# A change to a kernel

A Trainium2 kernel in raw Bass. Each change is traced through the code before it is run; then its result is given, and at the end why.

## The inputs

From the reference program:

~~~python
kernel_name = 'mk_flamingo_gated_d2_seqx_r8_a7bb2d'
~~~

The reference program's inputs, by name, type and shape:

~~~text
x: float32 [64, 64, 256]
ctx_2048: float32 [64, 64, 256]
g_xattn: float32 [2]
g_ffn: float32 [2]
L0_xattn_q_w: float32 [256, 2048]
L0_xattn_q_b: float32 [2048]
L0_xattn_k_w: float32 [256, 2048]
L0_xattn_k_b: float32 [2048]
L0_xattn_v_w: float32 [256, 2048]
L0_xattn_v_b: float32 [2048]
L0_xattn_ki_w: float32 [256, 2048]
L0_xattn_ki_b: float32 [2048]
L0_xattn_vi_w: float32 [256, 2048]
L0_xattn_vi_b: float32 [2048]
L0_xattn_o_w: float32 [2048, 256]
L0_xattn_o_b: float32 [256]
L0_xattn_nq_s: float32 [2048]
L0_xattn_nkt_s: float32 [2048]
L0_xattn_nki_s: float32 [2048]
L0_ffn_W: float32 [256, 256]
L0_ffn_b: float32 [256]
L0_ffn_lora_A: float32 [8, 16, 256]
L0_ffn_lora_B: float32 [8, 256, 16]
L0_ffn_gate_w: float32 [8, 256]
L0_ffn_gate_b: float32 [8]
L1_ffn_A: float32 [8, 64, 256]
L1_ffn_Bw: float32 [8, 256, 64]
L1_ffn_Wg: float32 [8, 256]
~~~

## The kernel

This version passes the check below. Parts that the changes do not touch are left out, as marked.

~~~python
from contextlib import ExitStack
import concourse.bass as bass
from concourse import mybir
F32 = mybir.dt.float32
F32R = mybir.dt.float32r
I32 = mybir.dt.int32
ALU = mybir.AluOpType
ACT = mybir.ActivationFunctionType
AXX = mybir.AxisListType.X
P = 128
BATCH, SEQ, D = 64, 64, 256
H, HD = 16, 128
INNER = H * HD
PAIRS = H // 2
DC = D // P
NT = 4
GT = NT * P
NG = BATCH * SEQ // GT
E0, R0 = 8, 16
E1, R1 = 8, 64
# ... lines 21 to 23 left out
B_NT = 2 * NT
# ... lines 25 to 30 left out
class Signal:
    def __init__(self, sem, per):
        self.sem, self.per = sem, per
    def count(self, g, i):
        return g * self.per + (i + 1)
    def wait(self, eng, g, i):
        if not isinstance(g, int) or self.count(g, i) > 0:
            eng.wait_ge(self.sem, self.count(g, i))
class Chain:
    def __init__(self, eng, sem):
        self.eng, self.sem, self.base, self.n = eng, sem, 0, 0
# ... lines 42 to 46 left out
    def wait(self):
        self.eng.wait_ge(self.sem, self.base + self.n)
    def link(self, ins):
        self.mark(ins)
        self.wait()
def rsqrt_guess(dve, chain, y, t, v):
    chain.link(dve.tensor_scalar(t.bitcast(I32), v.bitcast(I32), 1, None, ALU.logical_shift_right))
    chain.link(dve.tensor_scalar(y.bitcast(I32), t.bitcast(I32), -1.0, float(RSQRT_SEED), ALU.mult, ALU.add))
def rsqrt_newton(dve, chain, y, t, v, steps):
    for _ in range(steps):
        chain.link(dve.tensor_tensor(t, y, y, ALU.mult))
        chain.link(dve.scalar_tensor_tensor(out=t, in0=t, scalar=-0.5, in1=v, op0=ALU.mult, op1=ALU.mult))
        chain.link(dve.scalar_tensor_tensor(out=y, in0=t, scalar=1.5, in1=y, op0=ALU.add, op1=ALU.mult))
def moments(dve, chain, moment, var_eps, stats):
    for t in range(NT):
        chain.mark(dve.bn_aggr(moment[:, t, :], stats[:, t, :]))
    chain.wait()
    chain.link(dve.tensor_scalar(var_eps, moment[:, :, 1], LN_EPS, None, ALU.add))
def is_body(b, n):
    return isinstance(b, int) and b == n
# ... lines 67 to 70 left out
                       pattern=[[-1, P]], channel_multiplier=1).then_inc(sem, 1)
IDENT_READY = 2
# ... lines 73 to 79 stand in the diff
    for n, (a, b) in enumerate(((0, 0), (0, 1), (1, 0))):
        last = pe.matmul(out, lhs[a], rhs[b], start=start and n == 0, stop=stop and n == 2, **kw)
    return last
def layers(nc, stack, x, ctx, g_xattn, g_ffn, q_w, q_b, ki_w, ki_b, vi_w, vi_b, o_w, o_b, nq_s, nki_s,
           lora_w, b0, lora_a, lora_b, gate_w, gate_b, exp_a, exp_b, wg1, out, v_dram, o_dram, c_dram):
    x_t = x.rearrange("b s d -> (b s) d").rearrange("(g t p) d -> g p t d", g=NG, p=P)
    c_t = ctx.rearrange("b s d -> (b s) d").rearrange("(g t p) d -> g p t d", g=NG, p=P)
    c_pairs = ctx.rearrange("(g q t b) s d -> t q g b s d", g=NG, q=2, t=2)
    out_t = out.rearrange("b s d -> (b s) d").rearrange("(g t p) d -> g p t d", g=NG, p=P)
    def sb(name, shape, dt=F32):
        return stack.enter_context(nc.sbuf_tensor(name, shape, dt))
# ... lines 91 to 105 left out
    qscale = sb("qscale", [P, H])
# ... lines 107 to 110 left out
    w_hi = {n: sb(f"{n}_hi", [P, DC, INNER], F32R) for n in "qk"}
    w_lo = {n: sb(f"{n}_lo", [P, DC, INNER], F32R) for n in "qk"}
# ... lines 113 to 116 left out
    xs = sb("xs", [P, DC, GT])
    cs = sb("cs", [P, DC, GT])
# ... lines 119 to 124 left out
    nt_t = sb("nt_t", [P, NT])
    sums = sb("sums", [P, 2 * NT])
# ... lines 127 to 134 stand in the diff
    xt_hi, xt_lo = both("xt", [P, DC, GT])
# ... lines 136 to 144 stand in the diff
    ao_hi, ao_lo = both("ao", [P, GT])
    with ExitStack() as early:
# ... lines 147 to 154 left out
    g1t = both("g1t", [P, DC, E1])
# ... lines 156 to 158 left out
    with ExitStack() as early:
# ... lines 160 to 163 left out
        raw_b1 = early.enter_context(nc.sbuf_tensor("raw_b1", [P, 2, E1, R1], F32))
# ... lines 165 to 169 left out
    x2t = both("x2t", [P, DC, GT])
# ... lines 171 to 173 left out
    ct = sb("ctf", [P, DC, GT])
    with ExitStack() as early:
        xa = early.enter_context(nc.sbuf_tensor("xa", [P, NT, C0 + E0], F32))
        xg = early.enter_context(nc.sbuf_tensor("xg", [P, NT, C0], F32))
        xgt = (early.enter_context(nc.sbuf_tensor("xgt_hi", [P, GT], F32R)),
               early.enter_context(nc.sbuf_tensor("xgt_lo", [P, GT], F32R)))
# ... lines 180 to 182 left out
    th = sb("th", [P, B_NT, DC, D])
# ... lines 184 to 196 left out
    gates = sb("gates", [P, NT, E0])
    csum = sb("csum", [P, NT])
# ... lines 199 to 205 stand in the diff
    s_ones = sem("s_ones")
    s_vec = sem("s_vec")
# ... lines 208 to 218 left out
    s_chain = sem("s_chain")
# ... lines 220 to 242 left out
    gr_read = signal("gr_read", 2 * NT)
# ... lines 244 to 250 left out
    qk_full = signal("qk_full", H)
    l_ready = signal("l_ready", H)
    e_ready = signal("e_ready", H)
    p_ready = signal("p_ready", H)
    pt_full = signal("pt_full", H)
    pt_ready = [signal(f"pt_ready{i}", H) for i in range(2)]
    pv_full = signal("pv_full", H)
    ao_hi_ready = signal("ao_hi_ready", H)
    ao_ready = signal("ao_ready", H)
# ... lines 260 to 309 left out
    CHOICE = [*(("xt3", j, "T", xt3_ready) for j in range(2)), ("gt", 0, "T", gt_ready), ("lg", 0, "T", lg1_read)]
# ... lines 311 to 313 left out
    SIDE = [*CHOICE, *EXPERTS, *MIXTURE,
            *(("tr", t, "N", tr_read) for t in range(NT)), ("xg", 0, "S", xgt_ready),
            *(("lora", j, "S", x2_ready) for j in range(2)), *(("gr", n, "N", gr_read) for n in range(2 * NT)),
            *CONTEXT, ("rk", 0, "N", rr_ready), *(("late", u, "W", late_lo) for u in range(7))]
    GROUP = {"N": 1, "S": -1, "T": -2, "W": 0}
    def parts_of(b):
        if 1 < b < NG - 1:
            return "TSN"
        return {-1: "N", 0: "NW", 1: "SN", NG - 1: "TS"}.get(b, "")
    HOME, count = {}, 0
    newest = [None] * 8
    FIRST = [*((("tr", t, "N", tr_read), 6 + t % 2) for t in range(NT)),
             *((("gr", n, "N", gr_read), (6, 7, 0, 1, 4, 5, 6, 7)[n]) for n in range(2 * NT)),
             (("rk", 0, "N", rr_ready), 6)]
    for (name, i, _, read), bank in FIRST:
        HOME[name, i, 0] = banks[bank], newest[bank]
        newest[bank] = read, 0, i
    for b in range(NG):
        for name, i, part, read in SIDE:
            if part in parts_of(b):
                bank = 6 + count % 2
                HOME[name, i, b + GROUP[part]] = banks[bank], newest[bank]
                newest[bank], count = (read, b + GROUP[part], i), count + 1
# ... lines 337 to 343 stand in the diff
           (LAST, [("lora", j, "S", x2_ready) for j in range(2)], (6, 7)), (LAST, [("xg", 0, "S", xgt_ready)], (0,)),
           (LAST, CONTEXT, (1, 0, 6, 7, 2, 3, 4, 5, 1, 0)), (NEXT, [("y", j, "T", y_ready) for j in range(2)], (6, 7)),
# ... lines 346 to 348 left out
    for g, uses, where in END:
        for (name, i, _, read), bank in zip(uses, where):
            HOME[name, i, g] = banks[bank], newest[bank]
            newest[bank] = (read, g, i)
# ... lines 353 to 356 left out
    def chosen(g, t):
        return v_sb[:, t // 2, 2 * (t % 2):2 * (t % 2) + 2, :].rearrange("p a n -> p (a n)") if g >= NEXT else hm[:, t % 2, :]
    def turned_rows(g, t):
        if g >= NEXT:
            return [v["q"][:, 0, t * C1:(t + 1) * C1].rearrange("p (k n) -> p k n", k=CT1) for v in (w_hi, w_lo)]
        return [v[:, t % 2, :, :] for v in hmt]
    def token_major(bank):
        return bank[:, :].rearrange("p (t c n) -> p t c n", t=2, c=DC)
    def feature_major(buf, i):
        return buf[:, :, 2 * i * P:2 * (i + 1) * P].rearrange("p c (t n) -> p t c n", t=2)
    def live(b, h):
        return 0 <= b - (h < 0) < NG
    late_uses = [
        ([(raw_w0[:, o, c * P:(c + 1) * P], P, c * D + o * P) for c in range(DC) for o in range(2)],
         [(c * D, D, [t[:, c, C0 + E0:M0] for t in m0t]) for c in range(DC)]),
        ([(raw_a0[:, c * P:(c + 1) * P], P, c * C0) for c in range(DC)]
# ... lines 373 to 375 left out
         + [(DC * C0 + DC * E0, DC * E1, [t[:, :, :].rearrange("p c e -> p (c e)") for t in g1t])]),
# ... lines 377 to 387 left out
    GRAM_AT = {(9, "d"): 0, (9, "e"): 1, (10, "b"): 2, (10, "d"): 3}
    AFF_AT = {(11, "b"): 0, (11, "d"): 1, (12, "b"): 2, (12, "d"): 3}
# ... lines 390 to 396 stand in the diff
        return [b - 2] if "T" in parts_of(b) and CHOICE_AT.get(name) == (h + H, p) else []
    LATE_AT = {(14, "c"): 0, (14, "d"): 1, (14, "e"): 2, (15, "a"): 3, (15, "b"): 4, (15, "c"): 5, (15, "d"): 6}
# ... lines 399 to 401 left out
        return v.rearrange("p (q t b n) -> p q b t n", q=2, t=2, b=2)
    def keys(t, b):
# ... lines 404 to 412 stand in the diff
        return pt[t * SEQ:(t + 1) * SEQ, :, :, t * SEQ:(t + 1) * SEQ]
    block = stack.enter_context(nc.Block())
    @block.sync
    def _(sp):
        def view(t, g):
            return t[g] if isinstance(g, int) else t[bass.ds(g, 1)].rearrange("g p t d -> p (g t) d")
        def load_inputs(g):
            gr_read.wait(sp, g - 1, 2 * NT - 1)
            sp.dma_start(xin[:, :, :], view(x_t, g)).then_inc(xin_in.sem, 16)
            for t in range(2):
                for q in range(2):
                    part = c_pairs[t, q]
                    part = part[g:g + 1] if isinstance(g, int) else part[bass.ds(g, 1)]
                    sp.dma_start(cin[t * SEQ:(t + 1) * SEQ, 2 * q:2 * q + 2, :],
# ... lines 427 to 440 left out
        def fetch_outputs(b, p):
            sp.wait_ge(o_full.sem, o_full.count(b, 2 * p - 3))
            if is_body(b, 1):
# ... lines 444 to 475 left out
        def load_residual(g):
            x2_ready.wait(sp, g - 1, 1)
# ... lines 478 to 543 left out
        out_sent.wait(sp, LAST, 31)
# ... lines 545 to 590 left out
    def _(act):
        def high_part(i):
# ... lines 593 to 596 left out
            act.activation(w_hi[n][:, c, :], raw[i][:, :], ACT.Copy).then_inc(s_whi, 1)
# ... lines 598 to 611 left out
        def normalise(g):
            act.wait_ge(scales_ready.sem, scales_ready.count(g, 0))
            for t in range(NT):
                last = act.activation(xin[:, t, :], xin[:, t, :], ACT.Identity, scale=rstd[:, t:t + 1],
                                      bias=shift[:, t:t + 1])
            last.then_inc(xn_ready.sem, 1)
        def transposed(g, t):
            act.wait_ge(tr_full.sem, tr_full.count(g, t))
            if t == 0:
                cs_kept.wait(act, g - 1, 15)
# ... lines 622 to 625 left out
        def split_context(g):
            act.wait_ge(tr_read.sem, tr_read.count(g, NT - 1))
            pj_full.wait(act, g - 1, 3 * (H - 1) + 1)
            act.activation(ct_hi[:, :, :], cs[:, :, :], ACT.Copy).then_inc(split_hi.sem, 1)
        def split_tokens(g):
            pj_full.wait(act, g - 1, 3 * (H - 1) + 2)
            act.activation(xt_hi[:, :, :], xs[:, :, :], ACT.Copy).then_inc(split_hi.sem, 1)
        def attn_hi(g, h):
            act.wait_ge(pv_full.sem, pv_full.count(g, h))
            act.activation(attention_parts(g, h)[0][:, :], attention_bank(g, h)[:, :], ACT.Identity,
                           bias=vecs[:, 4 * H + h % H:4 * H + h % H + 1]).then_inc(ao_hi_ready.sem, 1)
# ... lines 637 to 647 stand in the diff
            bank = pj_ps[(3 * h + j) % 2]
            if j == 0:
                act.activation(k_sb[:, h % 2, :], bank[:, :], ACT.Identity,
                               bias=vecs[:, 3 * H + h:3 * H + h + 1]).then_inc(pj_read.sem, 1)
            elif j == 1:
                t = 2 * (h % 2)
# ... lines 654 to 660 stand in the diff
            for t in tiles:
                last = act.activation(xn[:, t, :], src[:, t, :], ACT.Identity, scale=rstd2[:, t:t + 1],
                                      bias=shift2[:, t:t + 1])
# ... lines 664 to 670 left out
        def gate_exp(s):
            act.wait_ge(gap_ready.sem, gap_ready.count(s, 0))
            act.activation(gexp[:, :], best[:, :], ACT.Exp).then_inc(gexp_ready.sem, 1)
# ... lines 674 to 676 left out
        def affinity(s, j):
            act.wait_ge(aff_full.sem, aff_full.count(s, j))
            act.activation(th[:, j, :, :].rearrange("p c d -> p (c d)"), bank_of("aff", j, s)[:, :], ACT.Tanh,
                           scale=0.5 * float(SEQ) ** -0.5).then_inc(th_ready.sem, 1)
        def turned_gates(s):
            act.wait_ge(gt_full.sem, gt_full.count(s, 0))
            act.activation(gt[:, :], bank_of("gt", 0, s)[0:E1, :], ACT.Copy).then_inc(gt_ready.sem, 1)
        def expert_exp(s):
            act.wait_ge(lg1_ready.sem, lg1_ready.count(s, 0))
            act.activation(ex1[:, :, :], lg1[:, :, :], ACT.Exp).then_inc(ex1_ready.sem, 1)
# ... lines 687 to 695 left out
        def choice_share(b, h, p):
            for e in choice_at(b, h, p, "xn3"):
                later_normalise(e, 2, x2, xn3_ready)
            for j in range(2):
                for e in choice_at(b, h, p, ("xt3", j)):
                    turned(e, "xt3", j, xt3_full, x2t[0], xt3_hi_ready)
# ... lines 702 to 705 left out
        def share(b, h, p):
            n, s, e, parts, at = b + 1, b - 1, b - 2, parts_of(b), (h, p)
            choice_share(b, h, p)
            if "T" in parts:
                if at == (3, "c"):
                    expert_high(e, 0)
                if at == (3, "d"):
                    expert_high(e, 1)
                if at == (4, "d"):
                    expert_high(e, 2)
                if at == (4, "e"):
                    expert_high(e, 3)
            if "S" in parts:
                if at == (5, "e"):
                    later_normalise(s, 0, xres, xn1_ready)
                if at == (6, "c"):
                    turned(s, "xt1", 0, xt1_full, x2t[0], xt1_hi_ready)
                if at == (6, "d"):
                    turned(s, "xt1", 1, xt1_full, x2t[0], xt1_hi_ready)
                if at in ROWS_AT:
                    mixture_rows(s, ROWS_AT[at])
                if at == (8, "a"):
                    gate_exp(s)
                if at == (8, "e"):
                    gated_high(s)
                if at == (10, "d"):
                    later_normalise(s, 1, x2, xn2_ready)
                if at in AFF_AT:
                    affinity(s, 2 * AFF_AT[at])
                    affinity(s, 2 * AFF_AT[at] + 1)
            if "N" in parts:
                if at == (6, "e"):
                    normalise(n)
                if at in TURN_AT:
                    transposed(n, TURN_AT[at])
            if "W" in parts:
                if p == "a" and h % 2 == 0 and 2 <= h // 2 + 1 < PAIRS:
                    value_high(h // 2 + 1)
                if p == "c" and h % 2:
                    output_high((h - 1) // 2)
                if at in LATE_AT:
# ... lines 747 to 752 stand in the diff
            if main:
# ... lines 754 to 772 stand in the diff
            for j in range(2):
                turned(LAST, "xt1", j, xt1_full, x2t[0], xt1_hi_ready)
            for t in range(NT):
                mixture_rows(LAST, t)
            for t in range(NT):
                expert_high(NEXT, t)
# ... lines 779 to 784 left out
            for j in range(2):
                turned(LAST, "xt3", j, xt3_full, x2t[0], xt3_hi_ready)
            turned_gates(LAST)
# ... lines 788 to 800 left out
        split_tokens(0)
# ... lines 802 to 811 left out
        for b in range(2, NG - 1):
            for h in range(H):
# ... lines 814 to 826 stand in the diff
        use = [0]
        def prep_bank():
# ... lines 829 to 855 left out
        def take(name, j, g):
            bank, before = HOME[name, j, g]
            if before is not None:
                read, group, i = before
                read.wait(pe, group, i)
            return bank
        def transposes(b, t):
            g, dst = b + 1, take("tr", t, b + 1)
            if t == 0:
                pe.wait_ge(xn_ready.sem, xn_ready.count(g, 0))
                pe.wait_ge(cin_in.sem, cin_in.count(g, 63))
                split_lo.wait(pe, g - 1, 1)
# ... lines 868 to 885 left out
                      start=True, stop=True).then_inc(rk_full.sem, 1)
        def prob_transpose(g, h):
# ... lines 888 to 895 stand in the diff
                                    prob[:, 2 * q:2 * q + 2, :].rearrange("p t l -> p (t l)"), ident[:, :])
            last.then_inc(pt_full.sem, 1)
        def attend(g, h):
# ... lines 899 to 904 left out
                    last = pe.matmul(dst[:, q, i], v_sb[:, (h // 2) % 2, 2 * q + i, (h % 2) * HD:(h % 2 + 1) * HD],
                                     pt[:, q, i, :], start=True, stop=True)
# ... lines 907 to 918 stand in the diff
            if is_body(g, 1 if h < 0 else 0):
                pe.wait_ge(s_olo, p + 1)
            else:
                pe.wait_ge(so_in[p % 2].sem, so_in[p % 2].count(g - 1, 16 * (h // 4) + 15))
            pe.wait_ge(ao_ready.sem, ao_ready.count(g, h))
            hi, lo = attention_parts(g, h)
            for t in range(NT):
                if h == 0 and t % 2 == 0:
                    x1_ready.wait(pe, g - 1, t // 2)
                s = slice(t * P, (t + 1) * P)
                last = three(pe, o_ps[t // 2][:, (t % 2) * D:(t % 2 + 1) * D], (hi[:, s], lo[:, s]),
                             (so[:, p % 2, 0, h % 2, :], so[:, p % 2, 1, h % 2, :]),
                             start=h % H == 0 and t % 2 == 0, stop=h % H == H - 1, skip_group_check=True)
            last.then_inc(o_full.sem, 1)
        def bank_for(g, u):
            pj_read.wait(pe, g, u - 2)
            return pj_ps[u % 2]
        def values(g, h):
            b, p = bank_for(g, 3 * h + 1), h // 2
            if is_body(g, 0):
                pe.wait_ge(s_vlo, p + 1)
            else:
                pe.wait_ge(sv_in[p % 2].sem, sv_in[p % 2].count(g - 1, 16 * (p // 2) + 15))
            for i in range(2):
                u = 2 * (h % 2) + i
                s = slice(u * P, (u + 1) * P)
                for c in range(DC):
                    last = three(pe, b[:, i * 2 * HD:(i + 1) * 2 * HD], (ct_hi[:, c, s], ct_lo[:, c, s]),
                                 (sv[:, p % 2, 0, c, :], sv[:, p % 2, 1, c, :]), start=c == 0, stop=c == DC - 1)
            last.then_inc(pj_full.sem, 1)
        def project(g, h, j):
            b = bank_for(g, 3 * h + j)
            n, hi, lo = ("k", ct_hi, ct_lo) if j == 0 else ("q", xt_hi, xt_lo)
            if h == 0:
                pe.wait_ge(split_lo.sem, split_lo.count(g, j // 2))
            cols = slice(h * HD, (h + 1) * HD)
            for c in range(DC):
                last = three(pe, b[:, :], (w_hi[n][:, c, cols], w_lo[n][:, c, cols]), (hi[:, c, :], lo[:, c, :]),
                             start=c == 0, stop=c == DC - 1)
            last.then_inc(pj_full.sem, 1)
# ... lines 959 to 1016 left out
        def turned_gates(s):
            dst = take("gt", 0, s)
            pe.wait_ge(xt3_ready.sem, xt3_ready.count(s, 1))
            for c in range(DC):
                last = three(pe, dst[0:E1, :], [v[:, c, :] for v in g1t], [v[:, c, :] for v in x2t],
                             start=c == 0, stop=c == DC - 1)
            last.then_inc(gt_full.sem, 1)
        def gate_logits(s):
            dst = take("lg", 0, s)
            pe.wait_ge(gt_ready.sem, gt_ready.count(s, 0))
            for t in range(NT):
                last = pe.transpose(dst[:, t * E1:(t + 1) * E1], gt[:, t * P:(t + 1) * P], ident[0:E1, 0:E1])
            last.then_inc(lg_full.sem, 1)
# ... lines 1030 to 1066 left out
        def share(b, h, p):
# ... lines 1068 to 1114 left out
                    norms(b)
            if "W" in parts and at in LATE_AT:
# ... lines 1117 to 1143 stand in the diff
                pe.matmul(bank[:, :], a1t[0][:, 0, 0:P], a1t[0][:, 0, :], start=True, stop=True)
        def end():
            for t in range(NT):
                expert_rows(NEXT, t)
# ... lines 1148 to 1156 left out
            for t in range(NT):
                expert_turned(NEXT, t)
# ... lines 1159 to 1177 left out
            for j in range(2):
                expert_out(NEXT, j)
            pe.wait_ge(scales[2].sem, scales[2].count(LAST, 0))
            awake(take("xt3", 0, LAST), 3)
            pe.wait_ge(xn_half[2], 1)
            turned(LAST, "xt3", 0, xn, xt3_full)
# ... lines 1184 to 1188 left out
            gate_logits(LAST)
# ... lines 1190 to 1215 left out
        project(0, 0, 0)
# ... lines 1217 to 1219 left out
        for h in range(H):
            if h == ATT_LAG:
# ... lines 1222 to 1225 left out
        for b in range(2, NG - 1):
            for h in range(H):
# ... lines 1228 to 1243 stand in the diff
    def _(dve):
        chain = Chain(dve, s_chain)
# ... lines 1246 to 1250 left out
        def weight_copies(n):
            v = (0, 3)[n] * H
            dve.tensor_copy(wt[:, :, D:D + 1], vecs[:, v:v + H].unsqueeze(2))
# ... lines 1254 to 1257 left out
        def low_part(i):
            n, c = "qk"[i // 2], i % 2
            dve.wait_ge(s_whi, i + 1)
            dve.tensor_tensor(w_lo[n][:, c, :], raw[i][:, :], w_hi[n][:, c, :].bitcast(F32),
# ... lines 1262 to 1270 left out
        def gram_copies(n):
            b = prepared()
            dve.tensor_copy(gram[:, n, 0, 0:P], b[:, 0:P])
            dve.tensor_scalar(gram[:, n, 0, P:D + 1], b[:, P:D + 1], 2.0, None, ALU.mult).then_inc(s_prepev, 1)
            b = prepared()
            dve.tensor_copy(gram[:, n, 1, P:D], b[:, P:D])
            dve.tensor_scalar(gram[:, n, 1, D:D + 1], b[:, D:D + 1], 2.0, None, ALU.mult).then_inc(s_prepev, 1)
# ... lines 1278 to 1281 left out
        def tile_variances():
            chain.wait()
            moments(dve, chain, moment, var_eps[:, :], stats)
            rsqrt_guess(dve, chain, rstd[:, :], nt_t[:, :], var_eps[:, :])
        def tile_scales():
            rsqrt_newton(dve, chain, rstd[:, :], nt_t[:, :], var_eps[:, :], 3)
            dve.scalar_tensor_tensor(out=shift[:, :], in0=moment[:, :, 0], scalar=-1.0, in1=rstd[:, :],
                                     op0=ALU.mult, op1=ALU.mult).then_inc(scales_ready.sem, 1)
        def gram_sums(g, t):
            dve.wait_ge(gr_full.sem, gr_full.count(g, t))
            if t > 0:
                dve.wait_ge(gr_read.sem, gr_read.count(g, 2 * t - 1))
            for n, src in enumerate((xin, cin)):
                b = bank_of("gr", 2 * t + n, g)
                dve.tensor_tensor_reduce(gram_j[:, n, :], b[:, 0:D], src[:, t, :], 1.0, b[:, D:D + 1], ALU.mult,
                                         ALU.add, sums[:, n * NT + t:n * NT + t + 1]).then_inc(gr_read.sem, 1)
        def square_norms(g):
            dve.wait_ge(gr_read.sem, gr_read.count(g, 2 * NT - 1))
            for n in range(2):
                half = slice(n * NT, (n + 1) * NT)
                chain.mark(dve.tensor_scalar(sums_b[:, half], sums[:, half], beta[:, n:n + 1],
                                             1.0 / INNER, ALU.add, ALU.mult))
            chain.wait()
            chain.link(dve.tensor_scalar(sums_b[:, :], sums_b[:, :], RMS_EPS, None, ALU.add))
            rsqrt_guess(dve, chain, rqk[:, :], nqk_t[:, :], sums_b[:, :])
            rsqrt_newton(dve, chain, rqk[:, :], nqk_t[:, :], sums_b[:, :], 1)
        def norm_factors():
            rsqrt_newton(dve, chain, rqk[:, :], nqk_t[:, :], sums_b[:, :], 2)
            for t in range(NT):
                last = dve.tensor_scalar(diag[:, t, :], ident[:, :], rqk[:, NT + t:NT + t + 1], None, ALU.mult)
            last.then_inc(diag_ready.sem, 1)
        def score_factors(g):
            dve.wait_ge(rk_full.sem, rk_full.count(g, 0))
            b = bank_of("rk", 0, g)
            for t in range(NT):
                for i in range(2):
                    rows = slice(i * SEQ, (i + 1) * SEQ)
                    last = dve.tensor_scalar(rr[rows, g % 2, t, :], b[rows, keys(t, i)],
                                             rqk[rows, t:t + 1], -float(HD) ** -0.5, ALU.mult, ALU.mult)
            last.then_inc(rr_ready.sem, 1)
        def split(g, n):
            lo, hi, src = ((ct_lo, ct_hi, cs), (xt_lo, xt_hi, xs))[n]
            dve.wait_ge(split_hi.sem, split_hi.count(g, n))
            dve.tensor_tensor(lo[:, :, :], src[:, :, :], hi[:, :, :].bitcast(F32),
# ... lines 1326 to 1331 stand in the diff
            dve.wait_ge(ao_hi_ready.sem, ao_hi_ready.count(g, h))
            hi, lo = attention_parts(g, h)
            dve.scalar_tensor_tensor(out=lo[:, :], in0=attention_bank(g, h)[:, :], scalar=vecs[:, v:v + 1],
# ... lines 1335 to 1350 stand in the diff
                dve.wait_ge(o_full.sem, o_full.count(g, H - 1))
                dve.wait_ge(xres_ready.sem, xres_ready.count(g, 0))
            rows = xres[:, 2 * i:2 * i + 2, :].rearrange("p t d -> p (t d)")
            dve.scalar_tensor_tensor(out=rows, in0=o_ps[i][:, :], scalar=tg[:, 0:1], in1=rows,
                                     op0=ALU.mult, op1=ALU.add).then_inc(x1_ready.sem, 1)
        def wide(v):
            return v.unsqueeze(2).to_broadcast([P, NT, E0])
# ... lines 1358 to 1360 left out
        def later_variances():
            chain.wait()
            moments(dve, chain, moment2, var_eps2[:, :], stats2)
            rsqrt_guess(dve, chain, rstd2[:, :], ntmp2[:, :], var_eps2[:, :])
        def later_scales(s, n):
            rsqrt_newton(dve, chain, rstd2[:, :], ntmp2[:, :], var_eps2[:, :], 3)
            dve.scalar_tensor_tensor(out=shift2[:, :], in0=moment2[:, :, 0], scalar=-1.0, in1=rstd2[:, :],
                                     op0=ALU.mult, op1=ALU.mult).then_inc(scales[n].sem, 1)
# ... lines 1369 to 1372 left out
        def mixture_base(s, t):
# ... lines 1374 to 1376 left out
            dve.scalar_tensor_tensor(out=xres[:, t, :], in0=bank_of("xa", t, s)[:, C0 + E0:M0], scalar=tg[:, 2:3],
                                     in1=xres[:, t, :], op0=ALU.mult, op1=ALU.add).then_inc(base_ready.sem, 1)
        def mixture_logits(s):
            dve.wait_ge(xa_ready.sem, xa_ready.count(s, NT - 1))
            chain.link(dve.tensor_tensor(lg0[:, :, :], xa[:, :, C0:C0 + E0],
                                         gbias[:, :].unsqueeze(1).to_broadcast([P, NT, E0]), ALU.add))
        def first_of_largest(values, top, pick):
            chain.link(dve.tensor_reduce(top, values, AXX, ALU.max))
            chain.link(dve.tensor_tensor(work[:, :, :], values, wide(top), ALU.is_ge))
            chain.link(dve.tensor_tensor(work[:, :, :], work[:, :, :], prefer[:, :, :], ALU.mult))
            chain.link(dve.tensor_reduce(best[:, :], work[:, :, :], AXX, ALU.max))
            chain.link(dve.tensor_tensor(pick, work[:, :, :], wide(best[:, :]), ALU.is_equal))
# ... lines 1389 to 1395 left out
        def mixture_weights(s):
# ... lines 1397 to 1402 left out
            chain.wait()
            chain.link(dve.tensor_tensor(gates[:, :, :], pick[0][:, :, :], pick[1][:, :, :], ALU.add))
            dve.tensor_tensor(xg[:, :, :].rearrange("p t (e r) -> p t e r", r=R0),
                              xa[:, :, 0:C0].rearrange("p t (e r) -> p t e r", r=R0),
                              gates[:, :, :].unsqueeze(3).to_broadcast([P, NT, E0, R0]),
                              ALU.mult).then_inc(xg_ready.sem, 1)
# ... lines 1409 to 1412 left out
        def residual(s, name, j, full, gate, src, ready):
            dve.wait_ge(full.sem, full.count(s, j))
            new, old = [v[:, 2 * j:2 * j + 2, :].rearrange("p t d -> p (t d)") for v in (tokens(s), src)]
            dve.scalar_tensor_tensor(out=new, in0=bank_of(name, j, s)[:, :], scalar=gate, in1=old,
                                     op0=ALU.mult, op1=ALU.add).then_inc(ready.sem, 1)
        def context_sum(s):
            dve.wait_ge(cin2_in.sem, cin2_in.count(s, 15))
            chain.link(dve.tensor_reduce(csum[:, :], cin2[:, :, :], AXX, ALU.add))
            dve.tensor_scalar(csum[:, :], csum[:, :], tgh[:, 0:1], None, ALU.mult).then_inc(csum_ready.sem, 1)
# ... lines 1422 to 1435 left out
        def chosen_expert(s, t):
            dve.wait_ge(h_full.sem, h_full.count(s, t))
            dve.tensor_tensor(chosen(s, t).rearrange("p (e r) -> p e r", e=E1),
                              bank_of("h", t, s)[:, :].rearrange("p (e r) -> p e r", e=E1),
                              coef[:, t, :].unsqueeze(2).to_broadcast([P, E1, R1]), ALU.mult).then_inc(hm_ready.sem, 1)
# ... lines 1441 to 1465 left out
        def share(b, h, p):
# ... lines 1467 to 1489 left out
            if "S" in parts:
# ... lines 1491 to 1514 left out
                if at == (9, "b"):
                    dve.wait_ge(base_ready.sem, base_ready.count(s, NT - 1))
                    out_sent.wait(dve, s - 1, 15)
# ... lines 1518 to 1553 left out
            if "W" in parts:
                if p == "a" and h % 2 == 0 and 2 <= h // 2 + 1 < PAIRS:
                    value_low(h // 2 + 1)
                if p == "c" and h % 2:
                    output_low((h - 1) // 2)
# ... lines 1559 to 1581 stand in the diff
            later_stats(src)
            later_variances()
            later_scales(s, n)
            normalise_half(n, src)
        def end():
# ... lines 1587 to 1591 left out
            for t in range(3):
                chosen_expert(NEXT, t)
            for j in range(2):
                turned_low(LAST, "xt1", j, xt1_hi_ready, xt1_ready)
            chosen_expert(NEXT, 3)
# ... lines 1597 to 1605 left out
            for t in range(NT):
                expert_low(NEXT, t)
# ... lines 1608 to 1612 left out
            for j in range(2):
                residual(NEXT, "y", j, y_full, tg[:, 3:4], x2, y_ready)
            for j in range(2):
                turned_low(LAST, "xt3", j, xt3_hi_ready, xt3_ready)
# ... lines 1617 to 1631 left out
        chain.mark(dve.tensor_tensor(bsq[:, 0, :], vecs[:, 0:H], vecs[:, 0:H], ALU.mult))
        chain.mark(dve.tensor_tensor(bsq[:, 1, :], vecs[:, 3 * H:4 * H], vecs[:, 3 * H:4 * H], ALU.mult))
        assert chain.n == BSQ_READY
        chain.link(dve.tensor_tensor(qscale[:, :], vecs[:, H:2 * H], vecs[:, 2 * H:3 * H], ALU.mult))
        chain.mark(dve.tensor_tensor(qbias[:, :], vecs[:, 0:H], qscale[:, :], ALU.mult))
        dve.tensor_reduce(beta[:, :], prepared()[:, 0:2 * H].rearrange("p (n h) -> p n h", n=2), AXX,
# ... lines 1638 to 1646 left out
        split(0, 0)
        split(0, 1)
# ... lines 1649 to 1659 left out
        dve.tensor_scalar(obias[:, :], obias[:, :], tg[:, 0:1], None, ALU.mult).then_inc(s_obias, 1)
        chain.mark(dve.tensor_scalar(bias0[:, :], bias0[:, :], tg[:, 2:3], None, ALU.mult))
        chain.link(dve.tensor_scalar(tgh[:, :], tg[:, 1:2], 0.5, None, ALU.mult))
        for h in range(H):
            if h == ATT_LAG:
                dve.wait_ge(s_ptzero, 1)
            step(0, h)
# ... lines 1667 to 1683 stand in the diff
        "L0_ffn_W", "L0_ffn_b", "L0_ffn_lora_A", "L0_ffn_lora_B", "L0_ffn_gate_w", "L0_ffn_gate_b",
        "L1_ffn_A", "L1_ffn_Bw", "L1_ffn_Wg"]
def build(nc, a, out):
    v_dram = nc.dram_tensor("v_scratch", (PAIRS, P, 2 * DC * 2 * HD), F32, kind="Internal").ap()
    o_dram = nc.dram_tensor("o_scratch", (PAIRS, P, 2 * 2 * D), F32, kind="Internal").ap()
    c_dram = nc.dram_tensor("c_scratch", (NG, P, DC * GT), F32, kind="Internal").ap()
# ... lines 1690 to 1695 left out
def kernel(**inputs):
# ... lines 1697 to 1706 left out
    out = nc.dram_tensor("out_dram", (BATCH, SEQ, D), F32, kind="ExternalOutput").ap()
    build(nc, args, out)
    return _run(nc, [arrays], core_ids=[0]).results[0]["out_dram"]
~~~

## The check

Each version is built for the chip and then run in the instruction-level simulator with its race detector on. The run must end, and the outputs must be finite and agree with the reference within bounds. A version can fail by a data race, a semaphore race, a deadlock, NaN or inf, wrong values, a read of memory that it has not written, or a refusal by the build. The simulator fills memory that was never written with NaN and refuses most reads of bytes that still belong to an earlier tile.

## Change 1, to the kernel above

~~~diff
--- before.py
+++ after.py
@@ -73,7 +73,7 @@
 BSQ_READY = 2
 PREP_USES = 2 + 2 * 10
 PREP_BANKS = 6
-TURN_LAG, ATT_LAG, OUT_LAG = 2, 3, 4
+TURN_LAG, ATT_LAG, OUT_LAG = 2, 3, 3
 POINTS = "abcde"
 DVE_LOWS, POOL_LOWS = (0, 3), (1, 2)
 def three(pe, out, lhs, rhs, start, stop, **kw):
@@ -127,8 +127,8 @@
     sums_b = sb("sums_b", [P, 2 * NT])
     rqk = sb("rqk", [P, 2 * NT])
     nqk_t = sb("nqk_t", [P, 2 * NT])
-    least = sb("least", [P, NT])
-    rsum = sb("rsum", [P, NT])
+    least = sb("least", [P, 2, NT])
+    rsum = sb("rsum", [P, 2, NT])
     rinv = sb("rinv", [P, NT])
     with ExitStack() as early:
         raw = [early.enter_context(nc.sbuf_tensor(f"raw{i}", [P, INNER], F32)) for i in range(4)]
@@ -136,9 +136,8 @@
     ct_hi, ct_lo = both("ct", [P, DC, GT])
     v_sb = sb("v_sb", [P, 2, NT, 2 * HD])
     k_sb = sb("k_sb", [P, 2, GT])
-    q_sb = sb("q_sb", [P, GT])
-    logit = sb("logit", [P, NT, SEQ])
-    expo = sb("expo", [P, NT, SEQ])
+    q_sb = sb("q_sb", [P, 2, GT])
+    logit = sb("logit", [P, 2, NT, SEQ])
     prob = sb("prob", [P, NT, SEQ])
     rr = sb("rr", [P, 2, NT, SEQ])
     pt = sb("pt", [P, 2, 2, P])
@@ -199,7 +198,7 @@
     lg1 = sb("lg1", [P, NT, E1])
     ex1 = sb("ex1", [P, NT, E1])
     coef = sb("coef", [P, NT, E1])
-    gt = sb("gt", [E1, GT])
+    gt = th[0:E1, 0, :, :].rearrange("p c d -> p (c d)")
     banks = [stack.enter_context(nc.psum_tensor(f"bank{i}", [P, 512], F32)) for i in range(8)]
     o_ps, pj_ps, at_ps, pv_ps, side = banks[0:2], banks[2:4], banks[4], banks[5], banks[6:8]
     s_ident = sem("s_ident")
@@ -337,7 +336,7 @@
     LAST, NEXT = NG - 1, NG - 2
     newest[0], newest[1] = (x1_ready, LAST, 0), (x1_ready, LAST, 1)
     newest[2], newest[3] = (ao_ready, LAST, H - 2), (pj_read, LAST, 3 * H - 1)
-    newest[4], newest[5] = (l_ready, LAST, H - 1), (ao_ready, LAST, H - 1)
+    newest[4], newest[5] = (ao_ready, LAST, H - 1), (ao_ready, LAST, H - 3)
     END = [(NEXT, CHOICE, (6, 7, 6, 7)), (NEXT, [("h", t, "T", hm_ready) for t in range(NT)], (2, 3, 4, 5)),
            (LAST, MIXTURE[0:2], (6, 7)), (LAST, [("xa", t, "S", xa_ready) for t in range(NT)], (0, 1, 0, 1)),
            (NEXT, [("hm", t, "T", hmt_ready) for t in range(NT)], (2, 3, 4, 5)),
@@ -390,7 +389,7 @@
     ATT_AT = {(13, "b"): 0, (13, "d"): 1}
     CHOICE_AT = {"xn3": (14, "d"), ("xt3", 0): (H, "b"), ("xt3", 1): (H, "d"), "gt": (H + 1, "b"),
                  "lg": (H + 1, "d"), "choice": (H + 1, "e"), "ex1": (H + 2, "a"), "scale": (H + 2, "a")}
-    LAST_CHOICE_AT = {"xn3": (14, "d"), ("xt3", 0): (15, "b"), ("xt3", 1): (15, "c"), "gt": (15, "e")}
+    LAST_CHOICE_AT = {"xn3": (14, "d"), ("xt3", 0): (15, "b"), ("xt3", 1): (15, "c")}
     def choice_at(b, h, p, name):
         if "S" in parts_of(b) and (LAST_CHOICE_AT if b == LAST else CHOICE_AT).get(name) == (h, p):
             return [b - 1]
@@ -404,9 +403,10 @@
         at = (t // 2 * 4 + b * 2 + t % 2) * SEQ
         return slice(at, at + SEQ)
     def attention_bank(g, h):
-        return pj_ps[0] if (g, h) == (LAST, H - 2) else pv_ps
+        return {(LAST, H - 2): pj_ps[0], (LAST, H - 1): at_ps}.get((g, h), pv_ps)
     def attention_parts(g, h):
-        return [v["k"][:, 0, 0:GT] for v in (w_hi, w_lo)] if (g, h) == (LAST, H - 2) else [ao_hi, ao_lo]
+        own = g == LAST and h >= H - 2
+        return [v["k"][:, h - (H - 2), 0:GT] for v in (w_hi, w_lo)] if own else [ao_hi, ao_lo]
     def turned_probs(g, h, t):
         return attention_bank(g, h)[t * SEQ:(t + 1) * SEQ, 0:2 * P].rearrange("p (q b n) -> p q b n", q=2, b=2)
     def pt_part(t):
@@ -637,11 +637,13 @@
         def exps(g, h):
             act.wait_ge(l_ready.sem, l_ready.count(g, h))
             for t in range(NT):
-                last = act.activation(expo[:, t, :], logit[:, t, :], ACT.Exp, scale=-1.0, bias=least[:, t:t + 1],
-                                      accum_out=rsum[:, t:t + 1])
+                last = act.activation(logit[:, h % 2, t, :], logit[:, h % 2, t, :], ACT.Exp, scale=-1.0, bias=least[:, h % 2, t:t + 1],
+                                      accum_out=rsum[:, h % 2, t:t + 1])
             last.then_inc(e_ready.sem, 1)
         def prob_copy(g, h):
             act.wait_ge(pt_full.sem, pt_full.count(g, h))
+            if g == LAST and h >= H - 2:
+                act.wait_ge(pv_full.sem, pv_full.count(g, h - 1))
             act.activation(pt_part(0), turned_probs(g, h, 0), ACT.Copy).then_inc(pt_ready[0].sem, 1)
         def project(g, h, j):
             act.wait_ge(pj_full.sem, pj_full.count(g, 3 * h + j))
@@ -654,7 +656,7 @@
                 act.activation(v_sb[:, (h // 2) % 2, t:t + 2, :],
                                bank[:, :].rearrange("p (t n) -> p t n", t=2), ACT.Copy).then_inc(pj_read.sem, 1)
             else:
-                act.activation(q_sb[:, :], bank[:, :], ACT.Identity, scale=qscale[:, h:h + 1],
+                act.activation(q_sb[:, h % 2, :], bank[:, :], ACT.Identity, scale=qscale[:, h:h + 1],
                                bias=qbias[:, h:h + 1]).then_inc(pj_read.sem, 1)
         def later_normalise(s, n, src, ready, tiles=range(NT)):
             act.wait_ge(scales[n].sem, scales[n].count(s, 0))
@@ -747,6 +749,7 @@
                     late_high(LATE_AT[at])
         def step(b, h):
             main = live(b, h)
+            final = main and h == H - 1 and not is_body(b, NG - 1)
             share(b, h, "a")
             if live(b, h - ATT_LAG):
                 attn_hi(b, h - ATT_LAG)
@@ -754,19 +757,22 @@
                 project(b, h, 0)
             share(b, h, "b")
             if live(b, h - TURN_LAG):
-                prob_copy(b, h - TURN_LAG)
-            share(b, h, "c")
-            if live(b, h - 1):
-                exps(b, h - 1)
+                exps(b, h - TURN_LAG)
             if main:
                 project(b, h, 1)
-                if h == H - 1 and not is_body(b, NG - 1):
+                if final:
                     split_context(b + 1)
+            share(b, h, "c")
+            soon = main and (h % 2 == 1 or (b, h) == (LAST, H - 2))
+            if soon:
+                project(b, h, 2)
+            if live(b, h - TURN_LAG):
+                prob_copy(b, h - TURN_LAG)
+            if main and not soon:
+                project(b, h, 2)
+            if final:
+                split_tokens(b + 1)
             share(b, h, "d")
-            if main:
-                project(b, h, 2)
-                if h == H - 1 and not is_body(b, NG - 1):
-                    split_tokens(b + 1)
             share(b, h, "e")
         def end():
             later_normalise(LAST, 0, xres, xn1_ready, (2, 3))
@@ -814,13 +820,15 @@
                 step(b, h)
         for h in range(H):
             step(LAST, h)
+        exps(LAST, H - 2)
         exps(LAST, H - 1)
+        prob_copy(LAST, H - 2)
         attn_hi(LAST, H - 3)
-        prob_copy(LAST, H - 2)
+        prob_copy(LAST, H - 1)
+        attn_hi(LAST, H - 2)
+        turned_gates(NEXT)
+        attn_hi(LAST, H - 1)
         expert_exp(NEXT)
-        attn_hi(LAST, H - 2)
-        prob_copy(LAST, H - 1)
-        attn_hi(LAST, H - 1)
         end()
     @block.tensor
     def _(pe):
@@ -888,8 +896,10 @@
             pe.wait_ge(p_ready.sem, p_ready.count(g, h))
             if (g, h) == (LAST, H - 2):
                 pj_read.wait(pe, g, 3 * H - 2)
+            elif (g, h) == (LAST, H - 1):
+                l_ready.wait(pe, g, h)
             else:
-                ao_ready.wait(pe, g, h - 2 if (g, h) == (LAST, H - 1) else h - 1)
+                ao_ready.wait(pe, g, h - 1)
             bank = attention_bank(g, h)
             for q in range(2):
                 last = pe.transpose(bank[:, q * P:(q + 1) * P],
@@ -907,12 +917,12 @@
             last.then_inc(pv_full.sem, 1)
         def scores(g, h):
             pe.wait_ge(pj_read.sem, pj_read.count(g, 3 * h + 2))
-            l_ready.wait(pe, g, h - 1)
+            l_ready.wait(pe, g, h - 1 if (g, h) == (LAST, H - 1) else h - 1 - h % 2)
             for t in range(NT):
                 for i in range(2):
                     s = slice(t * P + i * SEQ, t * P + (i + 1) * SEQ)
-                    last = pe.matmul(at_ps[i * SEQ:(i + 1) * SEQ, t * SEQ:(t + 1) * SEQ],
-                                     q_sb[:, s], k_sb[:, h % 2, keys(t, i)], start=True, stop=True)
+                    last = pe.matmul(at_ps[i * SEQ:(i + 1) * SEQ, (h % 2 * NT + t) * SEQ:(h % 2 * NT + t + 1) * SEQ],
+                                     q_sb[:, h % 2, s], k_sb[:, h % 2, keys(t, i)], start=True, stop=True)
             last.then_inc(qk_full.sem, 1)
         def output(g, h):
             p = (h % H) // 2
@@ -1117,27 +1127,33 @@
                 late_turned(LATE_AT[at])
         def step(b, h):
             main = live(b, h)
-            if live(b, h - OUT_LAG):
-                output(b, h - OUT_LAG)
+            if (b, h) == (0, 2):
+                gr_read.wait(pe, 0, 2 * NT - 1)
+            if h % 2 == 0 and live(b, h - 2):
+                scores(b, h - 2)
+                scores(b, h - 1)
+            if (b, h) == (LAST, H - 1):
+                scores(b, h - 1)
             if live(b, h - ATT_LAG):
                 attend(b, h - ATT_LAG)
             share(b, h, "a")
             if main and (b, h) != (0, 0):
                 project(b, h, 0)
             share(b, h, "b")
+            if main:
+                values(b, h)
+            share(b, h, "c")
             if (b, h) == (0, 1):
                 norms(-1)
-                gr_read.wait(pe, 0, 2 * NT - 1)
-            if live(b, h - 1):
-                scores(b, h - 1)
+            if main:
+                project(b, h, 2)
             if live(b, h - TURN_LAG):
                 prob_transpose(b, h - TURN_LAG)
-            share(b, h, "c")
-            if main:
-                values(b, h)
             share(b, h, "d")
-            if main:
-                project(b, h, 2)
+            if live(b, h - OUT_LAG):
+                output(b, h - OUT_LAG)
+            if (b, h) == (LAST, H - 1):
+                scores(b, h)
             share(b, h, "e")
         def awake(bank, n):
             for _ in range(n):
@@ -1228,16 +1244,15 @@
                 step(b, h)
         for h in range(H):
             step(LAST, h)
-        scores(LAST, H - 1)
-        gate_logits(NEXT)
-        output(LAST, H - 4)
+        turned_gates(NEXT)
+        prob_transpose(LAST, H - 2)
         attend(LAST, H - 3)
-        prob_transpose(LAST, H - 2)
+        prob_transpose(LAST, H - 1)
         attend(LAST, H - 2)
-        prob_transpose(LAST, H - 1)
         output(LAST, H - 3)
         attend(LAST, H - 1)
         output(LAST, H - 2)
+        gate_logits(NEXT)
         output(LAST, H - 1)
         end()
     @block.vector
@@ -1326,6 +1341,8 @@
                               ALU.subtract).then_inc(split_lo.sem, 1)
         def prob_copy(g, h):
             dve.wait_ge(pt_full.sem, pt_full.count(g, h))
+            if g == LAST and h >= H - 2:
+                dve.wait_ge(pv_full.sem, pv_full.count(g, h - 1))
             dve.tensor_copy(pt_part(1), turned_probs(g, h, 1)).then_inc(pt_ready[1].sem, 1)
         def attn_lo(g, h):
             v = 4 * H + h % H
@@ -1335,16 +1352,19 @@
                                      in1=hi[:, :].bitcast(F32), op0=ALU.add,
                                      op1=ALU.subtract).then_inc(ao_ready.sem, 1)
         def logits(g, h):
-            dve.wait_ge(qk_full.sem, qk_full.count(g, h))
+            dve.wait_ge(qk_full.sem, qk_full.count(g, h if (g, h) == (LAST, H - 2) else h + 1 - h % 2))
             if h == 0:
                 dve.wait_ge(rr_ready.sem, rr_ready.count(g, 0))
-            chain.link(dve.tensor_tensor(logit[:, :, :], at_ps[:, 0:NT * SEQ].rearrange("p (t l) -> p t l", t=NT),
-                                         rr[:, (g - (h < 0)) % 2, :, :], ALU.mult))
-            dve.tensor_reduce(least[:, :], logit[:, :, :], AXX, ALU.min).then_inc(l_ready.sem, 1)
+            u = h % 2
+            chain.link(dve.tensor_tensor(logit[:, u, :, :], at_ps[:, u * NT * SEQ:(u + 1) * NT * SEQ].rearrange(
+                "p (t l) -> p t l", t=NT), rr[:, (g - (h < 0)) % 2, :, :], ALU.mult))
+            dve.tensor_reduce(least[:, u, :], logit[:, u, :, :], AXX, ALU.min).then_inc(l_ready.sem, 1)
         def probabilities(g, h):
             dve.wait_ge(e_ready.sem, e_ready.count(g, h))
-            chain.link(dve.reciprocal(rinv[:, :], rsum[:, :]))
-            dve.tensor_tensor(prob[:, :, :], expo[:, :, :], rinv[:, :].unsqueeze(2).to_broadcast([P, NT, SEQ]),
+            if (g, h) == (LAST, H - 1):
+                dve.wait_ge(pt_full.sem, pt_full.count(g, h - 1))
+            chain.link(dve.reciprocal(rinv[:, :], rsum[:, h % 2, :]))
+            dve.tensor_tensor(prob[:, :, :], logit[:, h % 2, :, :], rinv[:, :].unsqueeze(2).to_broadcast([P, NT, SEQ]),
                               ALU.mult).then_inc(p_ready.sem, 1)
         def first_residual(g, i):
             if i == 0:
@@ -1559,23 +1579,27 @@
                 if at in LATE_AT:
                     late_low(LATE_AT[at])
         def step(b, h):
-            if h == 0 and not is_body(b, 0) and live(b, 0):
+            first = h == 0 and not is_body(b, 0) and live(b, 0)
+            if first:
                 split(b, 0)
-            if live(b, h - TURN_LAG):
-                probabilities(b, h - TURN_LAG)
-            if h == 0 and not is_body(b, 0) and live(b, 0):
-                split(b, 1)
+            if h % 2 == 0 and live(b, h - 2):
+                logits(b, h - 2)
+                logits(b, h - 1)
+            if (b, h) == (LAST, H - 1):
+                logits(b, h - 1)
             share(b, h, "a")
             if live(b, h - ATT_LAG):
                 attn_lo(b, h - ATT_LAG)
-            if is_body(b, 0) and h == 1:
+            if first:
+                split(b, 1)
+            if (b, h) == (0, 1):
                 score_factors(0)
-            if live(b, h - 1):
-                logits(b, h - 1)
+            share(b, h, "b")
+            if live(b, h - TURN_LAG):
+                probabilities(b, h - TURN_LAG)
+            share(b, h, "c")
             if live(b, h - TURN_LAG):
                 prob_copy(b, h - TURN_LAG)
-            share(b, h, "b")
-            share(b, h, "c")
             share(b, h, "d")
             share(b, h, "e")
         def scales_at_once(s, n, src):
@@ -1667,17 +1691,17 @@
         for b in range(1, NG):
             for h in range(H):
                 step(b, h)
+        logits(LAST, H - 1)
         probabilities(LAST, H - 2)
-        logits(LAST, H - 1)
+        probabilities(LAST, H - 1)
+        prob_copy(LAST, H - 2)
+        attn_lo(LAST, H - 3)
+        prob_copy(LAST, H - 1)
+        attn_lo(LAST, H - 2)
+        attn_lo(LAST, H - 1)
         expert_logits(NEXT)
         expert_choice(NEXT)
-        prob_copy(LAST, H - 2)
-        attn_lo(LAST, H - 3)
-        probabilities(LAST, H - 1)
-        attn_lo(LAST, H - 2)
-        prob_copy(LAST, H - 1)
         expert_scale(NEXT)
-        attn_lo(LAST, H - 1)
         end()
 _INS = ["x", "ctx_2048", "g_xattn", "g_ffn", "L0_xattn_q_w", "L0_xattn_q_b", "L0_xattn_ki_w", "L0_xattn_ki_b",
         "L0_xattn_vi_w", "L0_xattn_vi_b", "L0_xattn_o_w", "L0_xattn_o_b", "L0_xattn_nq_s", "L0_xattn_nki_s",
~~~

### Trace

1. Hunks in diff order.
- `OUT_LAG` goes from 4 to 3.
- `least`, `rsum`, `q_sb` and `logit` gain a leading 2 indexed by `h % 2`; `expo` goes.
- `gt` becomes a view of `th[0:E1, 0]`.
- `newest[4]`, `newest[5]` change, and "gt" leaves `LAST_CHOICE_AT`.
- `attention_bank`/`attention_parts` send (LAST, 15) to `at_ps` and to row 1 of the k weights.
- ACT: `exps` works in place, `prob_copy` gains a `pv_full` wait for the last two heads, and `step` and the tail are reordered.
- PE: `prob_transpose`, `scores`, `step` and the tail change. Scores come in pairs.
- DVE: `prob_copy`, `logits`, `probabilities`, `step` and the tail change.

2. Space per partition: `expo` frees 4·64·4 = 1024 B and `gt` 2048 B. `logit` adds 1024, `q_sb` 2048, and `least` and `rsum` 16 each. The net is +32 B. The total cannot be formed, and the growth is tiny.

3. Can scores overwrite `at_ps` while DVE reads it? At step h = 4 PE runs `scores(2)`, waiting `l_ready` of head 1, and `scores(3)`, waiting `3 - 1 - 1` = 1. DVE's `logits(2)` waits `qk_full` of `2 + 1 - 0` = 3, and `logits(3)` waits 3. So both halves of bank 4 (columns 0-255 and 256-511) are written before any read, and the next pair waits for head 3. At h = 0 of body b the pair is -2, -1; `count(b, -2)` = 16b - 1, which is head 14 of the body before, and -1 % 2 = 1 in Python. The Trainium skill's PSUM page says that two engines in one bank and quadrant collide even at disjoint columns, so this whole-pair wait is needed, and it is there.

4. The last body splits the pair. At step 15 PE runs `scores(14)` (waits `l_ready` 13), then at the end `scores(15)`, which waits `l_ready` 14 by the special case. DVE's `logits(14)` waits only `qk_full` 14 and sits at the start of step 15; `logits(15)` is first in the tail. No overlap and no cycle.

5. `q_sb` and `k_sb` reuse: ACT's write for head h waits `pj_full` of 3h or 3h+2. For h = 6, PE issued `scores(4)` at the top of step 6, before `project(6, 0)`. For h = 7, `scores(5)` was at step 6 too. TensorE matmuls complete in program order, as the skill's TensorE page says, so the increment covers the older reads.

6. `logit[u]`, `least[u]`, `rsum[u]`: `logits(4)` at step 6 overwrites what `probabilities(2)` read at step 4. That read is proven finished because DVE's `prob_copy(2)` waited `pt_full` 2, whose transpose waited `p_ready` 2. For head 5 at step 6 the older head is 3, closed by `prob_copy(3)` in step 5. `exps` in place waits `l_ready`, which the min reduction carries.

7. `prob` and `rinv` stay single. Normally `prob_copy(h-1)` waited `pt_full` before the next `probabilities`. In the tail `probabilities(15)` precedes `prob_copy(14)`; the added `pt_full.count(g, h - 1)` wait covers it.

8. `pt`: in body steps `attend(h-3)` precedes `prob_transpose(h-2)` on PE, so `pt_full` proves the old reads done. In the tail `prob_transpose(14)` precedes `attend(13)`, and `prob_transpose(15)` precedes `attend(14)`. Both copies therefore wait `pv_full` of h-1, on ACT and on DVE.

9. Tail as a schedule. DVE `logits(15)`; ACT `exps(14)`, `exps(15)`; DVE `probabilities(14)`; PE transpose 14 into `pj_ps[0]` (waits `pj_read` 46, whose bank is 46 % 2 = 0); DVE `probabilities(15)`; PE `attend(13)`, then transpose 15 into `at_ps` after `l_ready` 15. ACT and DVE copy 14, drain 13; PE `attend(14)`; copies of 15, drain 14; `output(13)`, `attend(15)`, `output(14)`. Each wait has an earlier producer. `gate_logits(NEXT)` needs `gt_ready`, set after ACT's `attn_hi(14)`. DVE then reaches `expert_logits`. No cycle. `newest` agrees: bank 4 ends with `ao_ready` 15, bank 5 with 13, bank 2 with 14.

10. Row 1 of the k weights: `project(15, 0)` is their last printed reader and precedes `attend(15)`. `turned_rows` uses "q". Other users in left-out lines cannot be checked.

11. `gt` over `th`: gates for s = b-2 are written at (1, "b"); `affinity` writes `th` from (11, "b"). The earlier `th` readers, at (13, ...) of the preceding body, feed x3 and `xt3_ready`, which `turned_gates` awaits. `gate_logits` precedes the affinity matmuls on PE, so `aff_full` covers its read. At the end gates of NEXT are read before `affinity(LAST)`, and those of LAST follow it.

12. Step order across engines: attend, attn, then points a, b, values and exps and probabilities, c, project 2 and transposes and copies, d, output, e. ACT's even-h `prob_copy` before `project(…, 2)` holds nothing back: PE's project 2 needs `pj_read` of u = 3h, already given, and at h = 0 also `split_lo` from DVE's `split(b, 1)`, which does not wait for that copy. The exception is body 0, step 1: DVE's `score_factors(0)` before point b awaits `norms(-1)` after PE's point c. PE before it needs `pj_read` 1 and 2 and `s_vlo` 1, none given by DVE after that point in printed lines. It closes there.

13. Bank 4 at the start: "gr" also uses it. The `gr_read` wait now stands at (0, 2), before the first scores; `norms` takes its own bank by `take`. Bank 5 and banks 0, 1 are first used later still.

14. `v_sb`: `project(2p+4, 1)` overwrites the half that `attend(2p+1)` read at the top of the same PE step; `pj_full` follows it. `ao`: `output(h-4)` ends step h-1, before `attend(h-3)`, so `attn_hi` is safe.

15. Does `OUT_LAG` 3 stall? `output(b, 0)` at step 3 after point d waits `x1_ready` of b-1. DVE must run `first_residual` before its step 4, whose `logits(2)` needs PE's step 4. The residual needs `o_full` of head 15, given at step 2. The residual's place is in left-out lines; the print does not settle this order.

16. `split(b, 1)` moved after `attn_lo`; its reader `project(b, 0, 2)` is after PE's point c, and ACT's `split_tokens` is at the end of step 15. It holds.

17. Forecast: every printed reuse has a wait. The riskiest new access is the paired use of `at_ps`, closed by `qk_full.count(g, … h + 1 - h % 2)` and the `l_ready` wait in `scores`. The residual's unseen place leaves some risk of deadlock. A pass is expected.

Verdict before the run: it passes the check (chance of passing: 77 in 100).

### Result

The version passed the check. It also gave the right result on a Trainium2 chip.

## Why change 1 passed

A near version failed with a data race:

~~~text
RaceCondition: Single-core race (core 0)
WRITE(rsum) without proper synchronization with prior op READ(rsum) which is DVE instruction #2165, but this WRITE is only synchronized with DVE instructions through #2164.
Prior Instruction I-18030 : DVE Reciprocal wait:S[e_ready]>=127 out=[dt.float32@rinv_set:[[4, 128], [1, 4]]] in=[dt.float32@rsum_set:[[4, 128], [1, 4]]]  update:S[s_chain]++1
Current Instruction I-3235 : ACT Activation wait:S[l_ready]>=128 out=[dt.float32@logit_set+256:[[512, 128], [1, 64]], dt.float32@rsum_set:[[4, 128], [1, 1]]] in=[dt.float32@logit_set+256:[[512, 128], [1, 64]], dt.float32@least_set+4:[[8, 128], [1, 1]], -1, 0] func=ActivationFunctionType.Exp 
~~~

From that version to this one:

~~~diff
--- before.py
+++ after.py
@@ -129,5 +129,5 @@
     nqk_t = sb("nqk_t", [P, 2 * NT])
     least = sb("least", [P, 2, NT])
-    rsum = sb("rsum", [P, NT])
+    rsum = sb("rsum", [P, 2, NT])
     rinv = sb("rinv", [P, NT])
     with ExitStack() as early:
@@ -639,5 +639,5 @@
             for t in range(NT):
                 last = act.activation(logit[:, h % 2, t, :], logit[:, h % 2, t, :], ACT.Exp, scale=-1.0, bias=least[:, h % 2, t:t + 1],
-                                      accum_out=rsum[:, t:t + 1])
+                                      accum_out=rsum[:, h % 2, t:t + 1])
             last.then_inc(e_ready.sem, 1)
         def prob_copy(g, h):
@@ -1364,5 +1364,5 @@
             if (g, h) == (LAST, H - 1):
                 dve.wait_ge(pt_full.sem, pt_full.count(g, h - 1))
-            chain.link(dve.reciprocal(rinv[:, :], rsum[:, :]))
+            chain.link(dve.reciprocal(rinv[:, :], rsum[:, h % 2, :]))
             dve.tensor_tensor(prob[:, :, :], logit[:, h % 2, :, :], rinv[:, :].unsqueeze(2).to_broadcast([P, NT, SEQ]),
                               ALU.mult).then_inc(p_ready.sem, 1)
~~~

The change moves `exps(LAST, H - 1)` directly behind `exps(LAST, H - 2)` on ACT, and `logits(LAST, H - 1)` ahead of `probabilities(LAST, H - 2)` on DVE. The only wait in `exps` is `l_ready`, so head 15's exponentials may run while DVE still takes the reciprocal of head 14's sums.

The near version kept one `rsum`. Its message names the pair: the Reciprocal behind `e_ready`>=127 (head 14 of the last group) reads `rsum_set`, and the Activation behind `l_ready`>=128 (head 15) writes it. The write is ordered only through DVE #2164, the read is #2165.

With `rsum[:, h % 2, :]` the two heads use different slots. Slot 1's previous reader is head 13's reciprocal; `chain.link` waits for it in step 15, before `logits(LAST, H - 1)` raises `l_ready`, so the same wait now suffices.

In ordinary steps ACT's `prob_copy(h-1)` comes before `exps(h)`. Its `pt_full` wait follows `p_ready`, which follows the reciprocal. The old kernel's tail ran `probabilities(LAST, H - 2)` before `logits(LAST, H - 1)`, so one `rsum` was protected there.

The deciding rule, that one engine's write must be ordered after another engine's earlier reads of the same bytes, comes from the message.

The trace in hindsight. The reuse checks in steps 3 to 9 carried the forecast, but the tail's `rsum` pair was never tested: step 9 lists `exps(14)`, `exps(15)` and then `probabilities(14)` without asking about it. Step 6 is false in "`logit[u]`, `least[u]`, `rsum[u]`: `logits(4)` at step 6 overwrites what `probabilities(2)` read": `logits` writes only `logit` and `least`; `rsum` is written by `exps` through `accum_out`, and `least` is read by `exps`. Step 12 is false in "attend, attn, then points a": on ACT and DVE `attn_hi` and `attn_lo` stand after `share(b, h, "a")`; its conclusions do not use that place. Steps 10, 11 and 15 rested partly on left-out lines. The pass settles step 15's deadlock doubt in the simulator, and the chip run gave the right result.

To carry over. When a tail is reordered so that a producer runs for two heads back to back, check every buffer it writes, accumulator outputs included, for the reader of the earlier head, since the waits between heads in the ordinary steps may be gone.
